# A change to a kernel

A Trainium2 kernel in raw Bass. Each change is traced through the code before it is run; then its result is given, and at the end why.

## The inputs

From the reference program:

~~~python
kernel_name = 'mk_seq_postln_d2_jaxref_r8_4fcd9f'
~~~

The reference program's inputs, by name, type and shape:

~~~text
L0_attn_x: float32 [4, 512, 128]
L0_attn_W_qkv: float32 [384, 128]
L0_attn_W_out: float32 [128, 128]
L0_ffn_shared_w1: float32 [512, 128]
L0_ffn_shared_w2: float32 [128, 512]
L0_ffn_experts_w1: float32 [8, 512, 128]
L0_ffn_experts_w2: float32 [8, 128, 512]
L0_ffn_gate_w: float32 [8, 128]
L1_attn_norm_w: float32 [128]
L1_attn_W_in: float32 [128, 512]
L1_attn_conv_w: float32 [256, 1, 4]
L1_attn_W_x: float32 [256, 96]
L1_attn_W_dt: float32 [64, 256]
L1_attn_b_dt: float32 [256]
L1_attn_A_log: float32 [256, 16]
L1_attn_D_param: float32 [256]
L1_attn_W_out: float32 [256, 128]
L1_ffn_w_router: float32 [128, 8]
L1_ffn_w_gate: float32 [8, 128, 512]
L1_ffn_w_up: float32 [8, 128, 512]
L1_ffn_w_down: float32 [8, 512, 128]
L1_ffn_ws_gate: float32 [128, 512]
L1_ffn_ws_up: float32 [128, 512]
L1_ffn_ws_down: float32 [512, 128]
~~~

## The kernel

This version passes the check below. Parts that the changes do not touch are left out, as marked.

~~~python
import numpy as np
import concourse.bass as bass
from concourse import mybir
from contextlib import ExitStack, contextmanager
F32 = mybir.dt.float32
BF16 = mybir.dt.bfloat16
I32 = mybir.dt.int32
U32 = mybir.dt.uint32
ALU = mybir.AluOpType
ACT = mybir.ActivationFunctionType
AXX = mybir.AxisListType.X
ds = bass.ds
P = 128
D = 128
NB = 4
S = 512
QT = S // P
T = NB * S
NT = T // P
NE = 8
HID = 512
HB = HID // P
ROUTED = (2 * T + NE * (P - 1)) // P
# ... lines 24 to 27 left out
EH = EI // P
# ... lines 29 to 35 left out
NEVER = -3.0e38
class Steps:
    def __init__(self, eng, sem):
        self.eng, self.sem, self.n, self.marks = eng, sem, 0, 0
# ... lines 40 to 43 left out
    def link(self, ins):
        self.mark(ins)
        self.eng.wait_ge(self.sem, self.n)
    @contextmanager
    def loop(self, lo, hi, per):
        base, before = self.n, self.marks
# ... lines 50 to 56 left out
        self.sem, self.base = sem, base
    def at(self, n):
        return self.sem, n + self.base
def build(nc, a, out):
    ctx = ExitStack()
    with ctx:
        def sb(name, shape, dt=F32):
            return ctx.enter_context(nc.sbuf_tensor(name, shape, dt))
        def sem(name):
            return ctx.enter_context(nc.semaphore(name))
# ... lines 67 to 72 left out
        before = sb("before", [P, P])
# ... lines 74 to 76 left out
        w1 = sb("w1", [P, (NE + 1) * HID])
        w2 = sb("w2", [P, (NE + 1) * HID])
        wg = sb("wg", [P, (NE + 1) * HID])
        wu = sb("wu", [P, (NE + 1) * HID])
        wd = sb("wd", [P, (NE + 1) * HID])
# ... lines 82 to 95 left out
        nT_all = sb("nT_all", [P, T])
# ... lines 97 to 104 left out
        logits = sb("logits", [P, NT, NE])
        rank8 = sb("rank8", [P, NE]); rank8i = sb("rank8i", [P, NE], I32)
        slot_row = sb("slot_row", [P, ROUTED]); slot_rowi = sb("slot_rowi", [P, ROUTED], I32)
        eq = sb("eq", [P, NT, NE]); sc = sb("sc", [P, NT, NE]); l2 = sb("l2", [P, NT, NE])
# ... lines 109 to 119 stand in the diff
        lane = sb("lane", [P, PAIRS], BF16); slot_of = sb("slot_of", [P, PAIRS], BF16)
        counti = sb("counti", [P, P], I32); count_up = sb("count_up", [P, P], BF16)
# ... lines 122 to 131 left out
        th, ga, hs, hT = ([wide[:, (2 * j + k) * HID:(2 * j + k + 1) * HID] for k in range(2)] for j in range(4))
        yout = [sb(f"yout{k}", [P, D]) for k in range(4)]
        work = sb("work", [P, 12 * 1024])
# ... lines 135 to 151 left out
        sT = [area(6720 + 2048 * k, HB, S) for k in range(2)]
        base = [wide[:, 0:T], area(0, T)]
# ... lines 154 to 162 left out
        dA = [area(8200 + 1024 * k, EH, S) for k in range(2)]
# ... lines 164 to 174 left out
        ps = ctx.enter_context(nc.psum_tensor("ps", [P, 8, 512], F32))
        def bank(k, n=512):
            return ps[:, k, 0:n]
# ... lines 178 to 184 left out
        def x_seq(b):
            return x_all[:, ds(b * QT * D, QT * D)].rearrange("p (q w) -> p q w", w=D)
        def tiles(ap):
            return ap.rearrange("p (q d) -> p q d", d=D)
# ... lines 189 to 204 left out
        normed_set = layers("normed_set", NB); kept = layers("kept", NB)
# ... lines 206 to 208 left out
        mask_set = layers("mask_set", 1); count_ps = layers("count_ps", 1)
        counts_taken = layers("counts_taken", 1)
# ... lines 211 to 213 left out
        sh_ps = layers("sh_ps", NB * HB); gate_set = layers("gate_set", 0); sT_set = layers("sT_set", NB * HB)
        sy_ps = layers("sy_ps", NB); base_set = layers("base_set", NB)
# ... lines 216 to 219 left out
        hs_set = layers("hs_set", ROUTED); hT_ps = layers("hT_ps", ROUTED)
        hT_set = layers("hT_set", ROUTED); y_ps = layers("y_ps", ROUTED)
# ... lines 222 to 231 left out
        a_set = sem("a_set"); xn_set = sem("xn_set")
# ... lines 233 to 252 left out
        before_ps, tiles_ps = (ps[:, 0, P + k * NT * NE:P + (k + 1) * NT * NE] for k in range(2))
# ... lines 254 to 261 left out
        def _(sp):
# ... lines 263 to 300 left out
            def spread_rows(b):
# ... lines 302 to 306 left out
                for j in range(NS):
# ... lines 308 to 312 left out
                    sp.dma_start(bc_all[j % 4], bc_rows[n:n + 1, :].to_broadcast([P, 2 * S])).then_inc(bc_loaded[j % 4], 16)
# ... lines 314 to 316 left out
            with sp.Fori(0, NB) as b:
                sp.wait_ge(*layer_out[1].at(b + 1))
                sp.dma_start(out[ds(b * S, S), :].rearrange("(q p) d -> p q d", p=P),
                             x_seq(b)).then_inc(out_stored, 16)
            sp.wait_ge(out_stored, 16 * NB)
        @block.tensor
        def _(pe):
            mm_ = nc.tensor.matmul
            tr = nc.tensor.transpose
            pe.wait_ge(ld_att, 64)
            mm_(bank(5, P), wq[:, :], wk[:, :], start=True, stop=True).then_inc(w_ps, 1)
            mm_(bank(6, P), wv[:, :], woT[:, :], start=True, stop=True).then_inc(w_ps, 1)
            pe.wait_ge(consts, 4)
            pe.wait_ge(w_set, 2)
            def project(b):
                pe.wait_ge(xb_loaded, b * 16 + 16)
                for q in range(QT):
                    last = tr(ps[:, 6, q * P:(q + 1) * P], xb[:, q, :], ident[:, :])
                last.then_inc(xbT_ps, 1)
                pe.wait_ge(xbT_set, b + 1)
                mm_(bank(5), wqk[:, :], xbT, start=True, stop=True).then_inc(qm_ps, 1)
# ... lines 338 to 354 stand in the diff
                    mm_(bank(q), qmT[:, q * P:(q + 1) * P], xbT, start=True, stop=True).then_inc(scores_ps, 1)
                pe.wait_ge(v_set, b + 1)
                if not final:
# ... lines 358 to 382 left out
            pe.wait_ge(ld_gate, 32)
# ... lines 384 to 444 stand in the diff
                        expert.clear()
                        return pe.value_load(slot_e[0:1, i:i + 1], min_val=0, max_val=NE * HID)
# ... lines 447 to 449 left out
                def step(m, k):
                    i = m * RING + k
                    x, h, t, y = i + 2, i + 1, i, i - 1
                    if valid(x):
# ... lines 454 to 456 left out
                        tr(bank(0, P), xin[q][:, 0:D], ident[:, :]).then_inc(x_ps[l].sem, 1)
                    if valid(h):
# ... lines 459 to 461 left out
                        wait_pos(pe, hs_set[l], h - 1)
# ... lines 463 to 468 left out
                    if valid(t):
                        p = k % 2
                        pe.wait_ge(*hs_set[l].at(t + 1))
                        wait_pos(pe, hT_set[l], t - 1)
# ... lines 473 to 475 left out
                    if valid(y):
                        p = (k - 1) % 2
                        e = expert_of(y, k - 1)
                        pe.wait_ge(*hT_set[l].at(y + 1))
# ... lines 480 to 487 left out
            pe.wait_ge(diag_set, 2 + EH)
# ... lines 489 to 495 stand in the diff
                    pe.wait_ge(delta_set, x)
                for q in range(QT):
                    last = tr(ps[:, LOOSE[0], q * P:(q + 1) * P], xn[:, q, :], ident[:, :])
                last.then_inc(xn_ps, 1)
            def convolve(x, h):
                pe.wait_ge(xnT_set, x + 1)
# ... lines 502 to 507 stand in the diff
                    last = mm_(bank(LOOSE[h]), w_conv[:, k, h * P:(h + 1) * P], xnT[:, k:k + S], start=(k == 0), stop=(k == KC - 1))
# ... lines 509 to 514 left out
            def project_low(x):
# ... lines 516 to 519 left out
                if x >= 2:
                    pe.wait_ge(*nT_set[1].at(x - 1))
# ... lines 522 to 524 left out
            def project_dt(x):
                pe.wait_ge(dts_set, x + 1)
                if x >= 2:
                    pe.wait_ge(*logits_set[1].at(x - 1))
# ... lines 529 to 602 left out
            for k in (2, 1):
# ... lines 604 to 613 stand in the diff
            steps = Steps(act, act_step)
            def cp(dst, src, **kw):
                return A(dst, src, ACT.Copy, **kw)
            act.wait_ge(w_ps, 1)
            cp(wqk[:, :], bank(5, P)).then_inc(w_set, 1)
            act.wait_ge(w_ps, 2)
            cp(wvo[:, :], bank(6, P)).then_inc(w_set, 1)
            def project(b):
                act.wait_ge(xbT_ps, b + 1)
                cp(xbT, bank(6)).then_inc(xbT_set, 1)
            def values(b):
                act.wait_ge(v_ps, b + 1)
                cp(v_all[:, ds(b * S, S)], bank(6)).then_inc(v_set, 1)
            def router(l, b, k=5):
                act.wait_ge(*nT_ps[l].at(b + 1))
                cp(nT_all[:, b * S:(b + 1) * S], bank(k)).then_inc(nT_set[l].sem, 1)
            def attend(b, first, final):
# ... lines 631 to 641 left out
                for q in range(QT):
                    act.wait_ge(pT_ps, b * QT + (q + 1))
                    cp(pT[q % 2], bank(7)).then_inc(pT_set, 1)
# ... lines 645 to 649 left out
            act.dma_start(w1[:], a["w1"]).then_inc(ld_f0, 16)
            for b in range(1, NB - 1):
# ... lines 652 to 670 stand in the diff
                    A(egap[:, :], gap[:, :], ACT.Exp).then_inc(egap_set[l].sem, 1)
                    if l:
                        act.wait_ge(*gap_set[l].at(2))
                        A(sc[:, :, :], l2[:, :, :], ACT.Exp).then_inc(egap_set[l].sem, 1)
                def step(m, k):
                    i = m * RING + k
                    h, t, y = i + 1, i, i - 1
                    if valid(h):
                        p = (k + 1) % 2
                        act.wait_ge(*h_ps[l].at(h + 1))
                        if l:
                            wait_pos(act, hs_set[l], h - 1)
                            A(th[p], bank(4 + p), ACT.Silu).then_inc(th_set[l].sem, 1)
                        else:
                            wait_pos(act, hT_ps[l], h - 1)
                            A(hs[p], bank(4 + p), ACT.Silu).then_inc(hs_set[l].sem, 1)
                    if valid(t):
# ... lines 688 to 690 left out
                        cp(hT[p], bank(2 + p)).then_inc(hT_set[l].sem, 1)
                    if valid(y):
                        q = (k - 1) % 4
# ... lines 694 to 702 stand in the diff
                for t in range(b * QT, b * QT + QT):
                    last = A(x_tile(t), tile_of(base[1], t), ACT.Identity, bias=pull[:, t:t + 1], scale=inv2[:, 0, t:t + 1])
# ... lines 705 to 707 left out
            A(a_neg[:, :], a_log[:, :], ACT.Exp).then_inc(a_set, 1)
            act.wait_ge(taps_ps, 1)
            cp(w_dt[DTR:DTR + 1, :], ps[DTR:DTR + 1, LOOSE[1], 0:EI]).then_inc(bias_set, 1)
# ... lines 711 to 723 left out
            def take_xnT(x):
                act.wait_ge(xn_ps, x + 1)
                A(xnT[:, KC - 1:KC - 1 + S], bank(LOOSE[0]), ACT.Copy, scale=norm_w[:, 0:1]).then_inc(xnT_set, 1)
# ... lines 727 to 803 left out
            act.preload_act_table(ACT.Exp)
            soft_parts(0)
            soft_log(0)
# ... lines 807 to 816 stand in the diff
        def _(dve):
# ... lines 818 to 823 left out
            def take_logits(l, b, k=6):
                dve.wait_ge(*logit_ps[l].at(b + 1))
                V.tensor_copy(logits[:].rearrange("p t e -> p (t e)")[:, ds(b * QT * NE, QT * NE)],
                              ps[:, k, 0:QT * NE]).then_inc(logits_set[l].sem, 1)
# ... lines 828 to 836 left out
            def norm_apply(l, b):
                dve.wait_ge(*rstd_set[l].at(b + 1))
                for q in range(QT):
                    last = V.tensor_scalar(normed[:, q, :], pre[:, q, :], mv[:, q, 0:1], rstd[:, q:q + 1],
                                           ALU.subtract, ALU.mult)
                last.then_inc(normed_set[l].sem, 1)
# ... lines 843 to 849 stand in the diff
                                                  scalar=rinv[:, q:q + 1], in1=x_tile(b * QT + q),
                                                  op0=ALU.mult, op1=ALU.add)
# ... lines 852 to 857 stand in the diff
                for q in range(QT):
                    dve.wait_ge(scores_ps, b * QT + (q + 1))
                    link(V.reduce_max(mx[:, q:q + 1], bank(q), AXX))
                    V.tensor_scalar(nmx[:, q:q + 1], mx[:, q:q + 1], -SCALE, None, ALU.mult).then_inc(nmax_set, 1)
                if not final:
# ... lines 863 to 870 stand in the diff
            link(V.tensor_copy(rank8[:, :], rank8i[:, :]))
            link(V.tensor_copy(slot_row[:, :], slot_rowi[:, :]))
            link(V.memset(carry[:, :, :], 1.0))
# ... lines 874 to 879 left out
            attend(0, True, False)
# ... lines 881 to 894 stand in the diff
                    return ap.unsqueeze(2).to_broadcast(tok_exp)
                def over_t(ap):
# ... lines 897 to 967 stand in the diff
                    link(V.tensor_tensor(held[:, :], held[:, :], vacant[:, :], ALU.add))
                    link(V.tensor_scalar(held_i[:, :], held[:, :], -1.0, 0.0, ALU.add, ALU.max))
                    link(V.tensor_scalar(source[:, :], held_i[:, :], T - 1, None, ALU.bitwise_and))
# ... lines 971 to 977 stand in the diff
                        link(V.reduce_sum(zsum[:, :], sc[:, :, :], AXX))
                        link(V.tensor_scalar(zsum[:, :], zsum[:, :], 1e-8, 1.0, ALU.mult, ALU.add))
                        link(V.tensor_tensor(den[:, :], zsum[:, :], egap[:, :], ALU.add))
                    else:
# ... lines 982 to 989 stand in the diff
                    if valid(x):
# ... lines 991 to 994 left out
                    if l and valid(h):
                        p = (k + 1) % 2
# ... lines 997 to 1044 stand in the diff
                        steps.mark(V.scalar_tensor_tensor(out=own[q], in0=tile_of(y_k[k], t), scalar=gates[k][:, t:t + 1],
                                                          in1=own[q], op0=ALU.mult, op1=ALU.add))
# ... lines 1047 to 1052 left out
            def variances(l, g):
# ... lines 1054 to 1057 left out
                V.tensor_scalar(spread[:, 0, first * QT:end * QT], v, LN_EPS, None, ALU.add).then_inc(var_set[l].sem, 1)
            def pull_mean(l, g):
                first, end = GROUPS[l][g]
                own = slice(first * QT, end * QT)
# ... lines 1062 to 1064 left out
            def norm_group(l, g):
                first, end = GROUPS[l][g]
                own = slice(first * QT, end * QT)
                if g == 0:
                    pull_mean(l, g)
                else:
                    dve.wait_ge(*std_set[l].at(g + 1))
                    link(V.tensor_tensor(std_inv[:, own], spread[:, 0, own], inv2[:, 0, own], ALU.mult))
                    V.tensor_tensor(rms[:, own], std_inv[:, own], inv2[:, 1, own], ALU.mult).then_inc(rms_set, 1)
                for b in range(first, end):
                    for t in range(b * QT, b * QT + QT):
                        last = V.tensor_scalar(x_tile(t), tile_of(base[l], t), all_mv[:, t, 0:1], inv2[:, 0, t:t + 1],
                                               ALU.subtract, ALU.mult)
                    last.then_inc(layer_out[l].sem, 1)
            moe(0)
# ... lines 1080 to 1087 stand in the diff
                            w_in[:, 0:EI].unsqueeze(1).to_broadcast([P, KC, EI]), ALU.mult).then_inc(taps_set, 1)
            def hand_over(x):
# ... lines 1090 to 1097 left out
                V.scalar_tensor_tensor(out=delta, in0=ps[:, LOOSE[0]:LOOSE[1] + 1:LOOSE[1] - LOOSE[0], :], scalar=0.0, in1=u2,
                                       op0=ALU.max, op1=ALU.add).then_inc(delta_set, 1)
# ... lines 1100 to 1102 left out
            def gate_sum(b):
                dve.wait_ge(y_sum, b * NS + NS)
                dve.wait_ge(zs_set, b * EH + EH)
                V.tensor_tensor(yg, ps[:, 6:8, :], zs[b % 2], ALU.mult).then_inc(yg_set, 1)
            def add_residual(b):
                dve.wait_ge(o_ps, b + 1)
                if b > 0:
                    dve.wait_ge(*normed_set[1].at(b))
                V.scalar_tensor_tensor(out=pre[:, :, :], in0=x_seq(b), scalar=2.0,
                                       in1=tiles(bank(LOOSE[1])), op0=ALU.mult, op1=ALU.add).then_inc(o_added, 1)
                dve.wait_ge(o_added, b + 1)
                norm_stats(lambda ins: ins.then_inc(stats_set[1].sem, 1))
            def state(n, j, between):
# ... lines 1116 to 1125 left out
                V.tensor_tensor_scan(st[j % 2].rearrange("p h t -> p (h t)"),
                                     dA[j % 2].rearrange("p h t -> p (h t)"),
                                     dbu.rearrange("p h t -> p (h t)"), 0.0,
                                     ALU.mult, ALU.add).then_inc(st_set, 1)
            def states(b):
                after, before = b > 0, b < NB - 1
                for j in range(NS):
                    def between():
                        if after and j == 1:
                            gate_sum(b - 1)
                        if after and j == 4:
                            add_residual(b - 1)
                        if after and j == 10:
                            take_logits(1, b - 1, LOOSE[1])
                    state(b * NS + j, j, between)
                if before:
                    hand_over(b + 1)
                    weigh_input(b + 1)
# ... lines 1144 to 1149 stand in the diff
            norm_group(0, 1)
            hand_over(0)
            weigh_input(0)
            for b in range(NB):
# ... lines 1154 to 1160 stand in the diff
        def _(pool):
            G = nc.gpsimd
# ... lines 1163 to 1167 left out
            G.memset(ones[:, :], 1.0).then_inc(consts, 1)
# ... lines 1169 to 1173 left out
            G.memset(eps[:, 1, :], RMS_EPS).then_inc(consts, 1)
            pool.wait_ge(consts, 4)
            G.memset(dts[DTR:DTR + 1, :], 1.0).then_inc(consts, 1)
            pool.wait_ge(consts, 5)
            G.iota(rank8i[:, :], pattern=[[-1, NE]], base=NE, channel_multiplier=0).then_inc(consts, 1)
            G.iota(counti[:, :], pattern=[[1, P]], base=0, channel_multiplier=0).then_inc(consts, 1)
            G.iota(group_i[:, :], pattern=[[1, PAIRS]], base=0, channel_multiplier=0).then_inc(consts, 1)
            G.iota(row_i[:, :], pattern=[[1, 1]], base=1, channel_multiplier=1).then_inc(consts, 1)
            G.iota(slot_rowi[:, :], pattern=[[P, ROUTED]], base=0, channel_multiplier=0).then_inc(consts, 1)
            def diagonals():
                pool.wait_ge(ld_ss, 16 * 10)
                pool.wait_ge(*kept[0].at(NB))
                pool.wait_ge(*nT_set[0].at(NB))
# ... lines 1187 to 1190 left out
                G.tensor_tensor(bias_diag.rearrange("p (h e) -> p h e", h=EH),
                                ident[:, :].unsqueeze(1).to_broadcast([P, EH, P]),
                                b_dt[:, :].unsqueeze(2).to_broadcast([P, EH, P]), ALU.mult).then_inc(diag_set, 1)
# ... lines 1194 to 1196 left out
            def inverse_std(l, b):
# ... lines 1198 to 1202 left out
                else:
                    link(pw)
                    link(G.tensor_tensor(shift[:, :], mv[:, :, 0], rstd[:, :], ALU.mult))
                    G.tensor_scalar(shift[:, :], shift[:, :], -1.0, None, ALU.mult).then_inc(rstd_set[l].sem, 1)
            def inverse_group(l, g):
                first, end = GROUPS[l][g]
                own = slice(first * QT, end * QT)
# ... lines 1210 to 1215 stand in the diff
                    pool.wait_ge(*normed_set[0].at(b + 1))
                    G.tensor_copy(x_seq(b), normed[:, :, :]).then_inc(kept[0].sem, 1)
# ... lines 1218 to 1220 left out
            def lost_part(x):
# ... lines 1222 to 1224 left out
                G.tensor_tensor(u2, u2, u1, ALU.add).then_inc(soft_fix, 1)
            def states(b):
                for j in range(NS):
# ... lines 1228 to 1232 left out
                    G.tensor_tensor(hc[j % 4], st[j % 2],
                                    bc_all[j % 4][:, S:2 * S].unsqueeze(1).to_broadcast([P, EH, S]), ALU.mult).then_inc(hc_set, 1)
# ... lines 1235 to 1242 left out
                    states(b)
                inverse_std(1, NB - 1)
# ... lines 1245 to 1250 stand in the diff
                    if i < ROUTED:
                        if i >= RING:
# ... lines 1253 to 1261 left out
                                             oob_is_err=False).then_inc(ys_sent[l][y % 4].sem, 16)
            norm_attention()
# ... lines 1264 to 1269 stand in the diff
    import concourse.bacc as bacc
    from concourse.bass_utils import run_bass_kernel_spmd
# ... lines 1272 to 1306 left out
~~~

## The check

Each version is built for the chip and then run in the instruction-level simulator with its race detector on. The run must end, and the outputs must be finite and agree with the reference within bounds. A version can fail by a data race, a semaphore race, a deadlock, NaN or inf, wrong values, a read of memory that it has not written, or a refusal by the build. The simulator fills memory that was never written with NaN and refuses most reads of bytes that still belong to an earlier tile.

## Change 1, to the kernel above

~~~diff
--- before.py
+++ after.py
@@ -109,11 +109,11 @@
         oh = [sb(f"oh{k}", [P, NT, NE]) for k in range(2)]
         mm = [sb(f"mm{k}", [P, NT]) for k in range(2)]
         ms = [sb(f"ms{k}", [P, NT]) for k in range(2)]
-        mask = sb("mask", [P, NT, NE])
+        mask = sb("mask", [P, NE, NT])
         gap = sb("gap", [P, NT]); egap = sb("egap", [P, NT]); den = sb("den", [P, NT]); zsum = sb("zsum", [P, NT])
         gates = [sb(f"gates{k}", [P, NT]) for k in range(2)]
         carry = sb("carry", [P, NE, NT])
-        tot = sb("tot", [P, NE, NT]); incl = sb("incl", [P, NE, NT])
+        incl = sb("incl", [P, NE, NT])
         cnt_i = sb("cnt_i", [P, NE], I32); cnt = sb("cnt", [P, NE]); ends = sb("ends", [P, NE]); offs = sb("offs", [P, NE])
         pos = sb("pos", [P, NT, NE]); posk = sb("posk", [P, NT, NE]); posf = sb("posf", [P, 2, NT])
         posi = sb("posi", [P, PAIRS], I32); lane_i = sb("lane_i", [P, PAIRS], I32); slot_i = sb("slot_i", [P, PAIRS], I32)
@@ -338,17 +338,45 @@
                 for q in range(QT):
                     last = mm_(ps[:, 6, q * P:(q + 1) * P], xbT[:, q * P:(q + 1) * P], wvo[:, :], start=True, stop=True)
                 last.then_inc(v_ps, 1)
-            def router(l, b):
+            def turn_rows(l, b):
                 pe.wait_ge(*normed_set[l].at(b + 1))
                 for q in range(QT):
                     last = tr(ps[:, 5, q * P:(q + 1) * P], normed[:, q, :], ident[:, :])
                 last.then_inc(nT_ps[l].sem, 1)
+            def score_rows(l, b):
                 pe.wait_ge(*nT_set[l].at(b + 1))
                 for q in range(QT):
                     last = mm_(ps[:, 6, q * NE:(q + 1) * NE], nT_all[:, b * S + q * P:b * S + (q + 1) * P], gate[l][:, :],
                                start=True, stop=True)
                 last.then_inc(logit_ps[l].sem, 1)
                 pe.wait_ge(*logits_set[l].at(b + 1))
+            def router(l, b):
+                turn_rows(l, b)
+                score_rows(l, b)
+            def shared_up(l, b, blocks=range(HB)):
+                pe.wait_ge(*nT_set[l].at(b + 1))
+                for j in blocks:
+                    n = b * HB + j
+                    own = slice(NE * HID + j * P, NE * HID + (j + 1) * P)
+                    if l == 0:
+                        if b > 1:
+                            pe.wait_ge(*sT_set[0].at(n - HB + 1))
+                        mm_(bank(4 + j if b else j), w1[:, own], nT_all[:, b * S:(b + 1) * S], start=True, stop=True).then_inc(sh_ps[0].sem, 1)
+                    else:
+                        if n >= 2:
+                            pe.wait_ge(*gate_set[1].at(n - 1))
+                        mm_(bank(4 + j % 2), wg[:, own], nT_all[:, b * S:(b + 1) * S], start=True, stop=True)
+                        mm_(bank(6 + j % 2), wu[:, own], nT_all[:, b * S:(b + 1) * S], start=True, stop=True)\
+                            .then_inc(sh_ps[1].sem, 1)
+            def shared_down(l, b):
+                pe.wait_ge(*sT_set[l].at((b + 1) * HB))
+                if b >= 2:
+                    pe.wait_ge(*base_set[l].at(b - 1))
+                for q in range(QT):
+                    for j in range(HB):
+                        last = mm_(ps[:, 2 + b % 2, q * P:(q + 1) * P], sT[b % 2][:, j, q * P:(q + 1) * P],
+                                   (wd if l else w2)[:, NE * HID + j * D:NE * HID + (j + 1) * D], start=(j == 0), stop=(j == HB - 1))
+                last.then_inc(sy_ps[l].sem, 1)
             def attend(b, first, final):
                 pe.wait_ge(qmT_set, b + 1)
                 for q in range(QT):
@@ -384,61 +412,51 @@
             for b in range(1, NB - 1):
                 attend(b, False, False)
             attend(NB - 1, False, True)
-            router(0, NB - 1)
-            def shared_up(l, b, blocks=range(HB)):
-                pe.wait_ge(*nT_set[l].at(b + 1))
-                for j in blocks:
-                    n = b * HB + j
-                    own = slice(NE * HID + j * P, NE * HID + (j + 1) * P)
-                    if l == 0:
-                        if b > 0:
-                            pe.wait_ge(*sT_set[0].at(n - HB + 1))
-                        mm_(bank(4 + j), w1[:, own], nT_all[:, b * S:(b + 1) * S], start=True, stop=True).then_inc(sh_ps[0].sem, 1)
-                    else:
-                        if n >= 2:
-                            pe.wait_ge(*sT_set[1].at(n - 1))
-                        mm_(bank(4 + j % 2), wg[:, own], nT_all[:, b * S:(b + 1) * S], start=True, stop=True)
-                        mm_(bank(6 + j % 2), wu[:, own], nT_all[:, b * S:(b + 1) * S], start=True, stop=True)\
-                            .then_inc(sh_ps[1].sem, 1)
+            pe.wait_ge(ld_f0, 32)
+            shared_up(0, 0, (0, 1, 2))
+            turn_rows(0, NB - 1)
+            shared_up(0, 0, (3,))
+            score_rows(0, NB - 1)
             def moe(l):
                 wa, wb, wc = ((w1, None, w2), (wg, wu, wd))[l]
                 hbank = (4, 6)
                 pe.wait_ge(*((ld_f0, 32), (ld_f1, 48))[l])
                 def counts():
                     pe.wait_ge(*mask_set[l].at(1))
-                    flat = mask[:, :, :].rearrange("p t e -> p (t e)")
+                    if l == 0:
+                        pe.wait_ge(*sT_set[0].at(HB))
+                    flat = mask[:, :, :].rearrange("p e t -> p (e t)")
                     mm_(before_ps, before[:, :], flat, start=True, stop=True)
                     mm_(tiles_ps, ones[:, :], flat, start=True, stop=True).then_inc(count_ps[l].sem, 1)
-                    pe.wait_ge(*counts_taken[l].at(1))
                 def table():
                     pe.wait_ge(*onehot_set[l].at(1))
                     for g in range(PAIRS):
                         last = mm_(ps[:, 1, 0:2 * ROUTED], lane_oh[:, g, :], marks[:, g, :, :].rearrange("p c s -> p (c s)"),
                                    start=(g == 0), stop=(g == PAIRS - 1))
                     last.then_inc(table_ps[l].sem, 1)
-                def shared_down(b):
-                    pe.wait_ge(*sT_set[l].at((b + 1) * HB))
-                    if b >= 2:
-                        pe.wait_ge(*base_set[l].at(b - 1))
-                    for q in range(QT):
-                        for j in range(HB):
-                            last = mm_(ps[:, 2 + b % 2, q * P:(q + 1) * P], sT[b % 2][:, j, q * P:(q + 1) * P],
-                                       wc[:, NE * HID + j * D:NE * HID + (j + 1) * D], start=(j == 0), stop=(j == HB - 1))
-                    last.then_inc(sy_ps[l].sem, 1)
                 if l == 0:
-                    shared_up(0, 0)
-                shared_up(l, 1, (0, 1))
+                    shared_up(l, 1, (0, 1, 2))
+                else:
+                    shared_up(l, 0, (3,))
                 counts()
-                shared_up(l, 1, (2, 3))
-                shared_down(0)
-                shared_up(l, 2)
-                shared_down(1)
-                shared_up(l, 3)
-                table()
-                shared_down(2)
-                shared_down(3)
+                shared_up(l, 1, (3,) if l == 0 else range(HB))
+                shared_down(l, 0)
+                if l == 0:
+                    shared_up(l, 2)
+                    shared_down(l, 1)
+                    table()
+                    shared_up(l, 3)
+                else:
+                    shared_up(l, 2, (0, 1))
+                    table()
+                    shared_down(l, 1)
                 pe.wait_ge(*expert_set[l].at(1))
-                pe.wait_ge(*base_set[l].at(NB))
+                pe.wait_ge(*counts_taken[l].at(1))
+                pe.wait_ge(*base_set[l].at(2))
+                if l:
+                    pe.wait_ge(*gate_set[1].at(2 * HB + 2))
+                else:
+                    pe.wait_ge(*sT_set[0].at(NB * HB))
                 expert = {}
                 def expert_of(i, k):
                     if isinstance(i, int):
@@ -489,7 +507,10 @@
             for k in range(2):
                 mm_(bank(6 + k), ones[:, :], tap_diag[:, k * 512:(k + 1) * 512], start=True, stop=True)
             mm_(ps[0:DTR + 1, LOOSE[1], 0:EI], ones[:, 0:DTR + 1], bias_diag, start=True, stop=True).then_inc(taps_ps, 1)
-            pe.wait_ge(a_set, 2)
+            pe.wait_ge(*hT_set[0].at(ROUTED))
+            shared_down(0, 2)
+            pe.wait_ge(bias_set, 1)
+            shared_down(0, 3)
             def turn_xn(x):
                 pe.wait_ge(xn_set, x + 1)
                 if x > 0:
@@ -502,6 +523,8 @@
                 if x == 0 and h == 0:
                     pe.wait_ge(taps_set, 1)
                     pe.wait_ge(bias_set, 1)
+                if x == 0 and h == 1:
+                    pe.wait_ge(*base_set[0].at(NB))
                 if h == 1 and x >= 2:
                     pe.wait_ge(o_added, x - 1)
                 for k in range(KC):
@@ -604,10 +627,14 @@
                 add_up(NB * NS - k, NS - k)
             project_out(NB - 1)
             pe.wait_ge(ld_f1, 48)
-            shared_up(1, 0)
+            shared_up(1, 0, (0, 1, 2))
             turn_normed(NB - 1)
             route_out(NB - 1)
             moe(1)
+            shared_up(1, 2, (2, 3))
+            shared_down(1, 2)
+            shared_up(1, 3)
+            shared_down(1, 3)
         @block.scalar
         def _(act):
             A = nc.scalar.activation
@@ -652,19 +679,23 @@
                 attend(b, False, False)
             act.dma_start(w2[:], a["w2"]).then_inc(ld_f0, 16)
             attend(NB - 1, False, True)
-            router(0, NB - 1)
-            def shared_silu(l, b):
-                for j in range(HB):
+            def shared_silu(l, b, blocks=range(HB)):
+                for j in blocks:
                     n = b * HB + j
                     act.wait_ge(*sh_ps[l].at(n + 1))
                     if l == 0:
                         if b >= 2:
                             act.wait_ge(*sy_ps[0].at(b - 1))
-                        A(sT[b % 2][:, j, :], bank(4 + j), ACT.Silu).then_inc(sT_set[0].sem, 1)
+                        A(sT[b % 2][:, j, :], bank(4 + j if b else j), ACT.Silu).then_inc(sT_set[0].sem, 1)
                     else:
                         if n >= 2:
                             act.wait_ge(*sT_set[1].at(n - 1))
-                        A(th[j % 2], bank(4 + j % 2), ACT.Silu).then_inc(gate_set[1].sem, 1)
+                        A(th[j % 2], bank(4 + j % 2), ACT.Silu)
+                        cp(ga[j % 2], bank(6 + j % 2)).then_inc(gate_set[1].sem, 1)
+            act.preload_act_table(ACT.Silu)
+            shared_silu(0, 0, (0, 1, 2))
+            router(0, NB - 1)
+            shared_silu(0, 0, (3,))
             def moe(l):
                 def exp_gaps():
                     act.wait_ge(*gap_set[l].at(1))
@@ -694,9 +725,13 @@
                         act.wait_ge(*y_ps[l].at(y + 1))
                         wait_pos(act, ys_sent[l][q], (m * (RING // 4) + (k - 1) // 4) * 16)
                         cp(yout[q][:, :], bank(1, D)).then_inc(yout_set[l].sem, 1)
-                for b in range(l, NB):
-                    shared_silu(l, b)
+                shared_silu(l, 1)
+                shared_silu(l, 2, (0, 1) if l else range(HB))
                 exp_gaps()
+                if l:
+                    act.wait_ge(*sT_set[1].at(2 * HB + 2))
+                else:
+                    shared_silu(l, 3)
                 slot_steps(act.Fori(0, LOOP_TRIPS), step)
             def last_norm(b):
                 act.wait_ge(pull_set, b + 2)
@@ -807,10 +842,14 @@
             for b in range(NB):
                 states(b)
             act.preload_act_table(ACT.Silu)
-            shared_silu(1, 0)
+            shared_silu(1, 0, (0, 1))
             apply_norm(NB - 1)
             router(1, NB - 1, LOOSE[0])
+            shared_silu(1, 0, (2, 3))
             moe(1)
+            act.wait_ge(*hs_set[1].at(ROUTED))
+            shared_silu(1, 2, (2, 3))
+            shared_silu(1, 3)
             for b in range(NB):
                 last_norm(b)
         @block.vector
@@ -843,7 +882,7 @@
             def reuse(l, b):
                 dve.wait_ge(*xs_stored[l].at(b * 16 + 16))
                 dve.wait_ge(*kept[l].at(b + 1))
-            def attend_norm(b):
+            def attend_norm(b, between=lambda: None):
                 dve.wait_ge(ctx_ps, b * QT + QT)
                 for q in range(QT):
                     last = V.scalar_tensor_tensor(out=pre[:, q, :], in0=ps[:, 4, q * P:(q + 1) * P],
@@ -852,6 +891,7 @@
                 last.then_inc(ctx_added, 1)
                 dve.wait_ge(ctx_added, b + 1)
                 norm_stats(lambda ins: ins.then_inc(stats_set[0].sem, 1))
+                between()
                 norm_apply(0, b)
             ATT_NORM = NORM_STEPS
             def attend(b, first, final):
@@ -863,8 +903,9 @@
                     take_qm(b + 1)
                 if not first:
                     attend_norm(b - 1)
-                    take_logits(0, b - 1)
-                    reuse(0, b - 1)
+                    if not final:
+                        take_logits(0, b - 1)
+                        reuse(0, b - 1)
                 dve.wait_ge(probs_set, b * QT + QT)
                 link(V.reciprocal(rinv, rs))
             dve.wait_ge(consts, 10)
@@ -881,14 +922,33 @@
             for b in range(1, NB - 1):
                 attend(b, False, False)
             attend(NB - 1, False, True)
-            attend_norm(NB - 1)
+            def last_but_one():
+                take_logits(0, NB - 2)
+                reuse(0, NB - 2)
+            EARLY = NT - QT
+            def top_two(t0, t1, done=link):
+                n = t1 - t0
+                own = slice(t0, t1)
+                def over_e(ap):
+                    return ap.unsqueeze(2).to_broadcast([P, n, NE])
+                src = logits
+                for k in range(2):
+                    link(V.reduce_max(mm[k][:, own], src[:, own, :], AXX))
+                    link(V.tensor_tensor(eq[:, own, :], src[:, own, :], over_e(mm[k][:, own]), ALU.is_equal))
+                    link(V.tensor_tensor(sc[:, own, :], eq[:, own, :], rank8[:, :].unsqueeze(1).to_broadcast([P, n, NE]), ALU.mult))
+                    link(V.reduce_max(ms[k][:, own], sc[:, own, :], AXX))
+                    link(V.tensor_tensor(oh[k][:, own, :], sc[:, own, :], over_e(ms[k][:, own]), ALU.is_equal))
+                    if k == 0:
+                        link(V.scalar_tensor_tensor(out=l2[:, own, :].rearrange("p t e -> p (t e)"),
+                                                    in0=oh[0][:, own, :].rearrange("p t e -> p (t e)"), scalar=NEVER,
+                                                    in1=logits[:, own, :].rearrange("p t e -> p (t e)"),
+                                                    op0=ALU.mult, op1=ALU.add))
+                        src = l2
+                done(V.tensor_tensor(mask.rearrange("p e t -> p t e")[:, own, :], oh[0][:, own, :], oh[1][:, own, :], ALU.add))
+            attend_norm(NB - 1, last_but_one)
+            dve.wait_ge(*logits_set[0].at(NB - 1))
+            top_two(0, EARLY)
             take_logits(0, NB - 1)
-            def shared_mult(b, *blocks):
-                for j in blocks:
-                    dve.wait_ge(*gate_set[1].at(b * HB + j + 1))
-                    if b >= 2:
-                        dve.wait_ge(*sy_ps[1].at(b - 1))
-                    V.tensor_tensor(sT[b % 2][:, j, :], th[j % 2], bank(6 + j % 2), ALU.mult).then_inc(sT_set[1].sem, 1)
             def moe(l):
                 tok_exp = [P, NT, NE]
                 def over_e(ap):
@@ -897,71 +957,46 @@
                     return ap.unsqueeze(1).to_broadcast(tok_exp)
                 def routing():
                     dve.wait_ge(*logits_set[l].at(NB))
-                    src = logits
-                    for k in range(2):
-                        link(V.reduce_max(mm[k][:, :], src[:, :, :], AXX))
-                        link(V.tensor_tensor(eq[:, :, :], src[:, :, :], over_e(mm[k][:, :]), ALU.is_equal))
-                        link(V.tensor_tensor(sc[:, :, :], eq[:, :, :], over_t(rank8[:, :]), ALU.mult))
-                        link(V.reduce_max(ms[k][:, :], sc[:, :, :], AXX))
-                        link(V.tensor_tensor(oh[k][:, :, :], sc[:, :, :], over_e(ms[k][:, :]), ALU.is_equal))
-                        if k == 0:
-                            link(V.scalar_tensor_tensor(out=l2[:, :, :].rearrange("p t e -> p (t e)"),
-                                                        in0=oh[0][:, :, :].rearrange("p t e -> p (t e)"), scalar=NEVER,
-                                                        in1=logits[:, :, :].rearrange("p t e -> p (t e)"),
-                                                        op0=ALU.mult, op1=ALU.add))
-                            src = l2
-                        yield
-                    V.tensor_tensor(mask[:, :, :], oh[0][:, :, :], oh[1][:, :, :], ALU.add).then_inc(mask_set[l].sem, 1)
+                    top_two(EARLY, NT, lambda ins: ins.then_inc(mask_set[l].sem, 1))
                     V.tensor_tensor(gap[:, :], mm[1][:, :], mm[0][:, :], ALU.subtract).then_inc(gap_set[l].sem, 1)
                     if l:
                         V.tensor_tensor(l2[:, :, :], logits[:, :, :], over_e(mm[0][:, :]),
                                         ALU.subtract).then_inc(gap_set[l].sem, 1)
-                    yield
                     dve.wait_ge(*count_ps[l].at(1))
-                    link(V.tensor_copy(tot[:, :, :], tiles_ps.rearrange("p (t e) -> p e t", e=NE)))
-                    V.tensor_copy(pos[:, :, :].rearrange("p t e -> p (t e)"), before_ps).then_inc(counts_taken[l].sem, 1)
-                    yield
-                    dve.wait_ge(*counts_taken[l].at(1))
                     flat = "p e t -> p (e t)"
-                    link(V.tensor_tensor_scan(incl[:, :, :].rearrange(flat), carry[:, :, :].rearrange(flat),
-                                              tot[:, :, :].rearrange(flat), 0.0, ALU.mult, ALU.add))
+                    link(V.tensor_tensor_scan(incl[:, :, :].rearrange(flat), carry[:, :, :].rearrange(flat), tiles_ps,
+                                              0.0, ALU.mult, ALU.add))
                     link(V.tensor_scalar(cnt_i[:, :], incl[:, :, NT - 1], float(P - 1), None, ALU.add))
                     link(V.tensor_scalar(cnt_i[:, :], cnt_i[:, :], 7, None, ALU.arith_shift_right))
-                    yield
                     link(V.tensor_scalar(cnt[:, :], cnt_i[:, :], float(P), None, ALU.mult))
                     link(V.tensor_tensor_scan(ends[:, :], ones[:, 0:NE], cnt[:, :], 0.0, ALU.mult, ALU.add))
                     link(V.tensor_tensor(offs[:, :], ends[:, :], cnt[:, :], ALU.subtract))
-                    link(V.tensor_tensor(incl[:, :, :], incl[:, :, :], tot[:, :, :], ALU.subtract))
-                    link(V.tensor_tensor(pos[:, :, :], incl[:, :, :].rearrange("p e t -> p t e"),
-                                         pos[:, :, :], ALU.add))
-                    yield
+                    link(V.tensor_tensor(incl[:, :, :].rearrange(flat), incl[:, :, :].rearrange(flat), tiles_ps, ALU.subtract))
+                    V.tensor_tensor(pos[:, :, :], incl[:, :, :].rearrange("p e t -> p t e"),
+                                    before_ps.rearrange("p (e t) -> p t e", e=NE), ALU.add).then_inc(counts_taken[l].sem, 1)
+                    dve.wait_ge(*counts_taken[l].at(1))
                     link(V.tensor_tensor(pos[:, :, :], pos[:, :, :], over_t(offs[:, :]), ALU.add))
                     for k in range(2):
                         link(V.tensor_tensor(posk[:, :, :], pos[:, :, :], oh[k][:, :, :], ALU.mult))
                         link(V.reduce_sum(posf[:, k, :], posk[:, :, :], AXX))
-                    yield
                     link(V.tensor_copy(posi[:, :], posf[:, :, :].rearrange("p k t -> p (k t)")))
                     V.tensor_scalar(lane_i[:, :], posi[:, :], P - 1, None, ALU.bitwise_and)
                     link(V.tensor_scalar(slot_i[:, :], posi[:, :], 7, None, ALU.arith_shift_right))
                     V.tensor_copy(lane[:, :], lane_i[:, :])
                     link(V.tensor_copy(slot_of[:, :], slot_i[:, :]))
-                    yield
                     by_lane, by_slot = [P, PAIRS, P], [P, PAIRS, ROUTED]
                     link(V.tensor_tensor(slot_oh, slot_of[:, :].unsqueeze(2).to_broadcast(by_slot),
                                          count_up[:, 0:ROUTED].unsqueeze(1).to_broadcast(by_slot), ALU.is_equal))
                     V.tensor_tensor(marks[:, :, 0, :], slot_oh, group_no[:, :].unsqueeze(2).to_broadcast(by_slot), ALU.mult)
                     V.tensor_scalar(marks[:, :, 1, :], slot_oh, row_no[:, 0:1], None, ALU.mult)
-                    yield
                     V.tensor_tensor(lane_oh, lane[:, :].unsqueeze(2).to_broadcast(by_lane),
                                     count_up[:, :].unsqueeze(1).to_broadcast(by_lane), ALU.is_equal).then_inc(onehot_set[l].sem, 1)
-                    yield
                     shp = [P, ROUTED, NE]
                     link(V.tensor_tensor(past[:, :, :], slot_row[:, :].unsqueeze(2).to_broadcast(shp),
                                          ends[:, :].unsqueeze(1).to_broadcast(shp), ALU.is_ge))
                     link(V.reduce_sum(slot_ef[:, :], past[:, :, :], AXX))
                     V.tensor_scalar(slot_e[:, :], slot_ef[:, :], float(NE - 1), float(HID),
                                     ALU.min, ALU.mult).then_inc(expert_set[l].sem, 1)
-                    yield
                     dve.wait_ge(*table_ps[l].at(1))
                     V.tensor_copy(vacant[:, :], ps[:, 1, ROUTED:2 * ROUTED])
                     link(V.tensor_scalar(held[:, :], ps[:, 1, 0:ROUTED], float(P), None, ALU.mult))
@@ -971,7 +1006,7 @@
                     link(V.tensor_scalar(vacant[:, :], held[:, :], 0.0, float(BACK), ALU.is_equal, ALU.mult))
                     V.scalar_tensor_tensor(out=dest[:, :], in0=held[:, :], scalar=-1.0, in1=vacant[:, :],
                                            op0=ALU.add, op1=ALU.add).then_inc(idx_set[l].sem, 1)
-                    yield
+                def gating():
                     dve.wait_ge(*egap_set[l].at(1))
                     if l:
                         dve.wait_ge(*egap_set[l].at(2))
@@ -982,8 +1017,6 @@
                         link(V.tensor_scalar(den[:, :], egap[:, :], 1.0, None, ALU.add))
                     link(V.reciprocal(gates[0][:, :], den[:, :]))
                     link(V.tensor_tensor(gates[1][:, :], gates[0][:, :], egap[:, :], ALU.mult))
-                    yield
-                route = routing()
                 def step(m, k):
                     i = m * RING + k
                     x, h = i + 2, i + 1
@@ -997,48 +1030,29 @@
                         dve.wait_ge(*th_set[l].at(h + 1))
                         wait_pos(dve, hT_ps[l], h - 1)
                         V.tensor_tensor(hs[p], th[p], bank(6 + p), ALU.mult).then_inc(hs_set[l].sem, 1)
-                def add_base(b):
-                    dve.wait_ge(*sy_ps[l].at(b + 1))
-                    dve.wait_ge(*(normed_set if l else kept)[l].at(b + 1))
-                    V.tensor_tensor(tiles(base[l][:, b * S:(b + 1) * S]), x_seq(b), tiles(bank(2 + b % 2)),
-                                    ALU.add).then_inc(base_set[l].sem, 1)
-                def go_on(n=1):
-                    for _ in range(n):
-                        next(route)
-                def mult(b, *blocks):
-                    if l:
-                        shared_mult(b, *blocks)
-                go_on(3)
-                mult(1, 0, 1)
-                go_on(3)
-                mult(1, 2, 3)
-                go_on()
-                if l:
-                    add_base(0)
-                go_on(2)
-                mult(2, 0, 1)
-                go_on()
-                if l == 0:
-                    add_base(0)
-                mult(2, 2, 3)
-                add_base(1)
-                go_on()
-                mult(3, 0, 1, 2, 3)
-                go_on()
-                add_base(2)
-                add_base(3)
-                go_on()
+                routing()
+                add_base(l, 0)
+                add_base(l, 1)
+                gating()
                 slot_steps(dve.Fori(0, LOOP_TRIPS), step)
                 if l:
                     for b in range(NB):
+                        if b >= 2:
+                            add_base(l, b)
                         combine(l, b)
                         variances(l, b)
                         if b:
                             pull_mean(l, b - 1)
                     pull_mean(l, NB - 1)
+            def add_base(l, b):
+                dve.wait_ge(*sy_ps[l].at(b + 1))
+                dve.wait_ge(*(normed_set if l else kept)[l].at(b + 1))
+                V.tensor_tensor(tiles(base[l][:, b * S:(b + 1) * S]), x_seq(b), tiles(bank(2 + b % 2)),
+                                ALU.add).then_inc(base_set[l].sem, 1)
             def combine(l, b):
                 own = [tile_of(base[l], b * QT + q) for q in range(QT)]
                 dve.wait_ge(*gathered[l][b % 2].at((b // 2 + 1) * 32))
+                dve.wait_ge(*base_set[l].at(b + 1))
                 for k in range(2):
                     for q in range(QT):
                         t = b * QT + q
@@ -1080,8 +1094,6 @@
             reuse(0, NB - 1)
             dve.wait_ge(a_set, 1)
             link(V.tensor_scalar(a_neg[:, :], a_neg[:, :], -1.0, None, ALU.mult))
-            link(V.memset(dA[0][:, 1, 0:1], 0.0))
-            V.memset(dA[1][:, 1, 0:1], 0.0).then_inc(a_set, 1)
             dve.wait_ge(taps_ps, 1)
             V.memset(xnT[:, 0:KC - 1], 0.0)
             V.tensor_tensor(w_conv[:, :, :], ps[:, 6:8, :].rearrange("p b (k e) -> p (b k) e", e=EI),
@@ -1144,6 +1156,11 @@
             combine(0, 0)
             variances(0, 0)
             norm_group(0, 0)
+            add_base(0, 2)
+            add_base(0, 3)
+            dve.wait_ge(*sy_ps[0].at(NB))
+            link(V.memset(dA[0][:, 1, 0:1], 0.0))
+            V.memset(dA[1][:, 1, 0:1], 0.0).then_inc(a_set, 1)
             for b in range(1, NB):
                 combine(0, b)
             variances(0, 1)
@@ -1154,7 +1171,8 @@
                 states(b)
             gate_sum(NB - 1)
             add_residual(NB - 1)
-            shared_mult(0, *range(HB))
+            dve.wait_ge(*logits_set[1].at(NB - 1))
+            top_two(0, EARLY)
             take_logits(1, NB - 1, LOOSE[1])
             moe(1)
         @block.gpsimd
@@ -1210,6 +1228,12 @@
                 pool.wait_ge(*var_set[l].at(g + 1))
                 some = slice(0, 2 - l)
                 G.tensor_tensor(inv2[:, some, own], spread[:, some, own], half[:, some, own], ALU.pow).then_inc(std_set[l].sem, 1)
+            def shared_mult(b, blocks=range(HB)):
+                for j in blocks:
+                    pool.wait_ge(*gate_set[1].at(b * HB + j + 1))
+                    if b >= 2:
+                        pool.wait_ge(*sy_ps[1].at(b - 1))
+                    G.tensor_tensor(sT[b % 2][:, j, :], th[j % 2], ga[j % 2], ALU.mult).then_inc(sT_set[1].sem, 1)
             def norm_attention():
                 def one(b):
                     inverse_std(0, b)
@@ -1245,6 +1269,10 @@
             def moe(l):
                 if l == 0:
                     diagonals()
+                else:
+                    shared_mult(0)
+                    shared_mult(1)
+                    shared_mult(2, (0, 1))
                 pool.wait_ge(*idx_set[l].at(1))
                 pool.wait_ge(*xs_stored[l].at(16 * NB))
                 for i in range(ROUTED + RING):
@@ -1264,6 +1292,8 @@
             moe(0)
             state_space()
             moe(1)
+            shared_mult(2, (2, 3))
+            shared_mult(3)
             for g in range(NB):
                 inverse_group(1, g)
 def kernel(**inputs):
~~~

### Trace

1. The hunks in order.
   - `mask` becomes [P, NE, NT] and `tot` goes.
   - PE: `router` splits into `turn_rows` (bank 5) and `score_rows` (bank 6). `shared_up` moves up ahead of `attend`, and `shared_down` moves out of `moe`. Sequence 0 of layer 0 uses banks 0-3.
   - PE `moe`: new order, with `counts_taken`, `base_set` and `sT_set`/`gate_set` waits before the slots.
   - PE after the layer 0 slots: `shared_down(0, 2)` and `(0, 3)` are late, `a_set` 2 is dropped, and `base_set` NB gates the first h=1 convolution.
   - PE after `moe(1)`: late shared blocks.
   - ACT: `shared_silu` by blocks, with `ga` copied from banks 6/7.
   - DVE: `between` hook, `top_two` by token range, straight-line routing, PSUM read directly, late `add_base`, memsets of `dA` moved.
   - Pool: `shared_mult` moves here.

2. Names and shapes. `own` selects [P, 12, 8], then [P, 4, 8]. `mask.rearrange("p e t -> p t e")[:, own, :]` has the same shape with steps 1 and 16. NT*NE = 128, so `before_ps` is columns 128-255 and `tiles_ps` 256-383 of bank 0. Count columns are now (e t), matching the flat views of `incl` and `carry`. `before_ps.rearrange("p (e t) -> p t e", e=NE)` matches `pos`. Each DVE instruction has one PSUM tensor, so the Trainium skill's limit of one holds. `add_base` is defined before it is called, and the printed routing has no `yield` left.

3. Do banks 0-3 collide in layer 0? The last scores there are read by DVE and ACT before the probabilities are transposed, and PE has passed `attend`. `shared_up(0, 0)` fills 0-3. `counts()` waits for `sT_set` 4 before writing bank 0, which also frees bank 1 for `table()` and 2/3 for `shared_down`. For b=1, bank 4 is free by `normed_set` NB, bank 5 by `nT_set` NB, and bank 6 by `logits_set` NB. For b=2, j=0, the wait is `sT_set` 5, the reader of bank 4 for b=1. Closed.

4. Can the late `take_logits(0, NB-2)` block PE? `score_rows` ends with `logits_set` NB-1. DVE now meets that only inside `attend_norm(NB-1)`, after `ctx_ps` 16. If PE called `router(0, NB-2)` before its last context matmuls, both would wait for ever. The position of that call is in left-out lines 358-382, so the printed lines do not decide it. ACT's printed part of `attend` finishes its `pT` copies before left-out lines 645-649, where its router call may stand. That fits a PE router after the context, without proving it.

5. Does that delay damage `normed`, `mv` or `rstd`? `last_but_one` runs `reuse(0, 2)` before `norm_apply(0, 3)` writes `normed`. The earlier `norm_apply(0, 2)` is ahead on the DVE queue, and its last instruction precedes the `stats_set` increment that lets Pool rewrite `rstd`. Before `top_two(0, 12)`, `logits_set` 3 is waited. Every dependent step inside uses `link`; the last call increments `mask_set`, after which PE reads. The earlier mask part was linked on DVE.

6. Layer 0 waits. PE runs up 1, counts, down 0, up 2, down 1, table, up 3. ACT runs silu 1, silu 2 (needs `sy_ps` 1), gaps, silu 3 (needs `sy_ps` 2). DVE routing needs only `count_ps` and `table_ps`, then adds bases 0 and 1. PE's `base_set` 2, `sT_set` 16 and `counts_taken` can all be met. They free banks 2/3, 4-7 and 0 before the slots. Keeping sT for b=2,3 through the slots needs nobody to write words 6720-10815 of `work`.

7. Who writes there? `dA` starts at 8200, inside that range. The DVE memsets of `dA` now follow `dve.wait_ge(*sy_ps[0].at(NB))`. The `xnT` memset and the `w_conv` write still come before it. Their addresses are left out, as are those of `tap_diag` and `bias_diag`; Pool already wrote the diagonals in parallel with live sT. The overlap of `xnT` or `w_conv` with sT stays open.

8. Late downs in layer 0. `hT_set` ROUTED frees banks 2 and 3. The bias matmul uses LOOSE[1], and `bias_set` 1 is waited before `shared_down(0, 3)` into bank 3. If LOOSE[1] is 3, that wait and the `base_set` 4 wait before the h=1 convolution close it. DVE's `add_base(0, 2)` and `(0, 3)` precede `hand_over(0)`. `base[0]` is `wide` 0-2047, while `hs` and `hT` occupy 2048-4095, so the slots do not touch it. `combine` waits for `base_set` b+1.

9. The dropped `a_set` 2. The second increment now comes after `sy_ps` 4. Had PE kept its wait before `shared_down`, that would be a cycle; its removal avoids it. The memsets and `a_neg` stand before `hand_over(0)` on DVE, whose output ACT's exponentials depend on, as far as the printed order shows.

10. Layer 1 shared values. ACT writes `th`, then `ga`, and the second increments `gate_set`. ScalarE's queue is strict FIFO by the Trainium skill's TensorE material, and PE's n-1 wait protects banks 4-7. For n=2, ACT waits `sT_set` 1, so Pool has read th[0] and ga[0]. Pool's operands are all SBUF, as the PSUM page requires. `ga` is `wide` 1024-2047; the last layer 0 use of `base[0]` there ends long before. Other aliases of `wide` are left out.

11. Does layer 1 cycle? Pool multiplies n=0..9; b=2 needs `sy_ps` 1, which PE issues before up 2. PE down 1 needs `sT_set` 8. ACT waits `sT_set` 10 before reusing `th` in the slots; PE waits `gate_set` 10. Both can be met without Pool's slot loop.

12. After the slots: PE's last y waits `hT_set` ROUTED, so banks 2-7 are read. ACT waits `hs_set` ROUTED before writing `th`. n=10 needs `sT_set` 9, already there. Pool finishes n=10..15 with `sy_ps` 2 at most, never needing DVE, then serves `inverse_group`. DVE's possible wait for `std_set` in `pull_mean(1, 0)` is therefore met. Down 2 needs `base_set` 1, down 3 needs 2, both set before the slots. DVE's base 2 waits `sy_ps` 3. No cycle.

13. Weighing. No printed line gives a fault. The riskiest points are PE's router position in the last `attend`, which would mean deadlock, and sT's long life beside the `xnT` and `w_conv` writes. For the riskiest printed access, the `dA` memsets over sT, `dve.wait_ge(*sy_ps[0].at(NB))` closes it. The forecast is a pass, with deadlock the likeliest failure.

Verdict before the run: it passes the check (chance of passing: 73 in 100).

### Result

The version passed the check. It also gave the right result on a Trainium2 chip.

## Why change 1 passed

A near version failed with a data race:

~~~text
RaceCondition: Single-core race (core 0)
READ(work) without proper synchronization with prior op WRITE(work) which is DVE instruction #681, but this READ is only synchronized with DVE instructions through #677.
Prior Instruction I-5581 : DVE TensorTensor wait:S[normed_set]>=7 out=[dt.float32@work_set+1024:[[12288, 128], [1, 512]]] in=[dt.float32@x_all_set+1024:[[2048, 128], [1, 512]], dt.float32@ps_set+1024:[[4096, 128], [1, 512]]] op=AluOpType.add  update:S[base_set]++1
[cut]
~~~

From that version to this one:

~~~diff
--- before.py
+++ after.py
@@ -1053,4 +1053,5 @@
                 own = [tile_of(base[l], b * QT + q) for q in range(QT)]
                 dve.wait_ge(*gathered[l][b % 2].at((b // 2 + 1) * 32))
+                dve.wait_ge(*base_set[l].at(b + 1))
                 for k in range(2):
                     for q in range(QT):
~~~

The most fragile place is `combine(1, b)` for b = 2 and 3. `add_base(l, b)` writes `base[1]`, in `work`, and `combine` then reads it as `in1=own[q]` on the same engine.

The rule comes from a skill page and the message agrees: the Vector engine's automatic DRAIN after each op does not make a same-engine read after write safe, so here the read needs a semaphore wait or an explicit drain that covers the write.

Before the change, all four `add_base` calls ran before the slots and PE held at `pe.wait_ge(*base_set[l].at(NB))`. The slot results that `gathered` reports came after that wait, so the read was ordered. The change lowers PE's wait to `base_set[l].at(2)` and puts `add_base` 2 and 3 after the loop, so `gathered` no longer covers them.

The near version lacks `dve.wait_ge(*base_set[l].at(b + 1))` in `combine`. Its message names a `TensorTensor` add waiting `normed_set` >= 7, writing `work` at 1024 and incrementing `base_set`. That is `add_base(1, 2)`: sequence 2, bank 2. The reader was synchronized only through DVE #677, while the write is #681. The text that names the reader is cut; it is likely `combine(1, 2)`.

With the added line DVE waits for the increment of that write before reading. This version passed in the simulator and gave the right result on the chip.

The trace in hindsight. The forecast was right. Step 8 held the deciding line, "`combine` waits for `base_set` b+1", but used it for layer 0 only. Step 12 placed layer 1's `add_base` 2 and 3 after the slots and tested only for cycles, never the read after write. Step 13 named the `dA` memsets as the riskiest access instead. 

Steps 4, 7, 9 and part of 12 rested on left-out lines. The passes settle step 4's doubt: no deadlock occurs at PE's router. On step 7's doubt, the race detector reported no conflict between `xnT` or `w_conv` and the live sT, and the chip's result was right.

To carry over. When a Vector write is moved from before a loop to just before its reader on the same engine, check whether the reader's old wait still implies that the write has completed; if not, the reader needs a wait or an explicit drain that covers the write, such as, here, the wait on the write's own semaphore.
